# A change to a kernel

A Trainium2 kernel in raw Bass. Each change is traced through the code before it is run; then its result is given, and at the end why.

## The inputs

From the reference program:

~~~python
kernel_name = 'mk_prb_d2_jaxref_r8_cd4c79'
~~~

The reference program's inputs, by name, type and shape:

~~~text
L0_attn_x: float32 [4, 512, 128]
L0_attn_Wq: float32 [512, 128]
L0_attn_Wk: float32 [512, 128]
L0_attn_Wv: float32 [1024, 128]
L0_ffn_gate_w: float32 [128, 8]
L0_ffn_gate_b: float32 [8]
L0_ffn_w1: float32 [8, 128, 512]
L0_ffn_b1: float32 [8, 512]
L0_ffn_w2: float32 [8, 512, 128]
L0_ffn_b2: float32 [8, 128]
L1_attn_Wq: float32 [64, 128]
L1_attn_Wk: float32 [64, 128]
L1_attn_Wphi: float32 [64]
L1_attn_Wy_w: float32 [128, 128]
L1_attn_Wy_b: float32 [128]
L1_attn_We_w: float32 [128, 64]
L1_attn_We_b: float32 [128]
L1_ffn_gate_w: float32 [128, 8]
L1_ffn_gate_b: float32 [8]
L1_ffn_w1: float32 [8, 128, 256]
L1_ffn_b1: float32 [8, 256]
L1_ffn_w2: float32 [8, 128, 256]
L1_ffn_b2: float32 [8, 256]
L1_ffn_wg: float32 [8, 256, 256]
L1_ffn_bg: float32 [8, 256]
L1_ffn_w3: float32 [8, 256, 128]
L1_ffn_b3: float32 [8, 128]
~~~

## The kernel

This version passes the check below. Parts that the changes do not touch are left out, as marked.

~~~python
from contextlib import ExitStack
import math
import concourse.bass as bass
from concourse import mybir
F32 = mybir.dt.float32
BF16 = mybir.dt.bfloat16
F16 = mybir.dt.float16
U32 = mybir.dt.uint32
ALU = mybir.AluOpType
ACT = mybir.ActivationFunctionType
AX = mybir.AxisListType
P = 128
B, N, D = 4, 512, 128
TOK = B * N
NT = TOK // P
TB = N // P
H, R = 8, 64
E = 8
CAP = 80
# ... lines 20 to 23 left out
DFF = 256
GT = DFF // P
A = 64
BLK = 64
PAIRS = BLK // 2
QUADS = 4
GROUPS = PAIRS // QUADS
# ... lines 31 to 36 stand in the diff
    pass
class Chain:
    def __init__(self, eng, sem, base=0):
        self.eng, self.sem, self.base, self.n = eng, sem, base, 0
    def step(self, ins):
        self.n += 1
        ins.then_inc(self.sem, 1)
        return self.n
    def done(self, n=None):
        self.eng.wait_ge(self.sem, self.base + (self.n if n is None else n))
    def link(self, ins):
        self.step(ins)
        self.done()
def per_tile(ap, n):
    return ap.unsqueeze(2).to_broadcast([P, ap.shape[1], n])
def first_max(dve, chain, values, desc, top, tie, rank, mask):
    chain.link(dve.reduce_max(top, values, axis=AX.X))
    chain.link(dve.tensor_tensor(tie, values, per_tile(top, E), ALU.is_equal))
    chain.link(dve.tensor_tensor(tie, tie, desc, ALU.mult))
    chain.link(dve.reduce_max(rank, tie, axis=AX.X))
    chain.link(dve.tensor_tensor(mask, desc, per_tile(rank, E), ALU.is_equal))
def norm_scale(dve, chain, x, stats, mv, std, rstd, var_ready, std_ready):
# ... lines 59 to 64 left out
    dve.tensor_scalar(std, mv[:, :, 1], LN_EPS, None, ALU.add).then_inc(var_ready, 1)
    dve.wait_ge(std_ready, 1)
    chain.link(dve.reciprocal(rstd, std))
def layers_kernel(nc, x, wqk, wv, gate0_w, gate0_b, w1, b1, w2, b2,
                  a_wq, a_wk, a_phi, a_wy, a_wyb, a_we, a_web,
                  gate1_w, gate1_b, e_w1, e_b1, e_w2, e_b2, e_wg, e_bg, e_w3, e_b3, out):
    g = Memory()
    g.gate0_w, g.gate0_b, g.gate1_w, g.gate1_b = gate0_w, gate0_b, gate1_w, gate1_b
    g.wqk, g.wv, g.w1, g.b1, g.w2, g.b2 = wqk, wv, w1, b1, w2, b2
    g.a_wq, g.a_wk, g.a_phi, g.a_wy, g.a_wyb, g.a_we, g.a_web = a_wq, a_wk, a_phi, a_wy, a_wyb, a_we, a_web
    g.e_w1, g.e_b1, g.e_w2, g.e_b2, g.e_wg, g.e_bg, g.e_w3, g.e_b3 = e_w1, e_b1, e_w2, e_b2, e_wg, e_bg, e_w3, e_b3
    with ExitStack() as ctx:
        def sb(name, shape, dt=F32):
            return ctx.enter_context(nc.sbuf_tensor(name, shape, dt))
        g.x1 = sb("x1", [P, NT, D])
        g.xnT = sb("xnT", [P, TOK])
# ... lines 81 to 92 stand in the diff
                v = v.rearrange("p (a b) -> p a b", a=shape[0])
            elif len(shape) == 3:
                v = v.rearrange("p (a b c) -> p a b c", a=shape[0], b=shape[1])
            return v
        g.disp = nc.dram_tensor("disp", (SLOTS, D), F32, kind="Internal").ap()
        g.eout = nc.dram_tensor("eout", (SLOTS, D), F32, kind="Internal").ap()
        g.x_tiles = x.rearrange("b (t p) d -> p (b t) d", p=P)
        g.out_tiles = out.rearrange("b (t p) d -> p (b t) d", p=P)
        g.xn = take(NT, D)
        g.wqk_sb = take(H, P)
        g.wv_sb = take(H * D)
        g.w1_sb = take(E, F0)
        g.w2_sb = take(E, FT, D)
        g.b1_sb = take(E, FT)
        g.b2_sb = take(E, D)
        g.gathered = take(NT, D)
        with ExitStack() as routing:
            def scratch(name, shape, dt=F32):
                return routing.enter_context(nc.sbuf_tensor(name, shape, dt))
# ... lines 112 to 130 left out
def normalise_and_route(nc, g):
    with ExitStack() as ctx:
        def sb(name, shape, dt=F32):
            return ctx.enter_context(nc.sbuf_tensor(name, shape, dt))
        def sem(name):
            return ctx.enter_context(nc.semaphore(name))
# ... lines 137 to 151 left out
        psX = ctx.enter_context(nc.psum_tensor("psX", [P, 4, 512], F32))
        psL = ctx.enter_context(nc.psum_tensor("psL", [P, NT, E], F32))
# ... lines 154 to 158 left out
        logits_done, shifted, exp_done = sem("logits_done"), sem("shifted"), sem("exp_done")
        mask_ready, counts_done, places = sem("mask_ready"), sem("counts_done"), sem("places")
        zero_ready, zero_out, scattered = sem("zero_ready"), sem("zero_out"), sem("scattered")
        block = ctx.enter_context(nc.Block())
        @block.sync
        def _(sp):
            sp.dma_start(g.x1[:], g.x_tiles).then_inc(x_in, 16)
            sp.dma_start(gw[:], g.gate0_w).then_inc(gate_in, 16)
            sp.dma_start(g.gateb[:], g.gate0_b.partition_broadcast(P)).then_inc(gate_in, 16)
            sp.wait_ge(zero_ready, 1)
            sp.dma_start(g.disp.rearrange("(t p) d -> p t d", p=P),
                         zeros[:].rearrange("p (t d) -> p t d", t=ST)).then_inc(zero_out, 16)
            sp.dma_start(g.wqk_sb, g.wqk).then_inc(w_in, 16)
            sp.dma_start(g.wv_sb, g.wv).then_inc(w_in, 16)
            sp.dma_start(g.w1_sb, g.w1.rearrange("e d f -> d e f")).then_inc(w_in, 16)
            sp.dma_start(g.w2_sb.rearrange("p e t d -> p (e t) d"),
                         g.w2.rearrange("e (t p) d -> p (e t) d", p=P)).then_inc(w_in, 16)
            sp.dma_start(g.b1_sb, g.b1).then_inc(w_in, 16)
            sp.dma_start(g.b2_sb[0:1, :, :], g.b2.rearrange("(o e) d -> o e d", o=1)).then_inc(w_in, 16)
            sp.wait_ge(w_in, 96)
        @block.gpsimd
        def _(pool):
            pool.memset(g.ident[:], 0.0).then_inc(pool_made, 1)
            pool.memset(tri[:], 1.0).then_inc(pool_made, 1)
            pool.memset(ones[:], 1.0).then_inc(consts, 1)
            pool.memset(zeros[:], 0.0).then_inc(zero_ready, 1)
            pool.wait_ge(pool_made, 2)
            pool.affine_select(out=g.ident[:], in_=g.ident[:], compare_op=ALU.not_equal, fill=1.0,
                               base=0, pattern=[[-1, P]], channel_multiplier=1).then_inc(consts, 1)
            pool.affine_select(out=tri[:], in_=tri[:], compare_op=ALU.is_ge, fill=0.0,
                               base=0, pattern=[[1, P]], channel_multiplier=-1).then_inc(consts, 1)
            pool.iota(g.desc[:], pattern=[[0, NT], [-1, E]], base=E, channel_multiplier=0,
                      allow_small_or_imprecise_dtypes=True).then_inc(consts, 1)
            pool.iota(place0[:], pattern=[[0, NT], [CAP, E]], base=-1, channel_multiplier=0,
                      allow_small_or_imprecise_dtypes=True).then_inc(consts, 1)
            pool.iota(past[:], pattern=[[P, NT]], base=DROPPED, channel_multiplier=1,
                      allow_small_or_imprecise_dtypes=True).then_inc(consts, 1)
            pool.wait_ge(places, 2)
            pool.wait_ge(zero_out, 16)
            pool.wait_ge(xn_ready, NT)
            for t in range(NT):
                pool.indirect_dma_start(
                    g.disp, bass.IndirectOffsetOnAxis(ap=scatter_at[:, t:t + 1], axis=0),
                    g.xn[:, t, :], None, bounds_check=SLOTS - 1, oob_is_err=False).then_inc(scattered, 16)
            pool.wait_ge(scattered, 16 * NT)
        @block.scalar
        def _(act):
            act.wait_ge(var_ready, 1)
            act.activation(g.std[:], g.std[:], ACT.Sqrt).then_inc(std_ready, 1)
            for c in range(4):
                act.wait_ge(xT_done, c + 1)
                act.activation(g.xnT[:, c * 512:(c + 1) * 512], psX[:, c, :], ACT.Copy).then_inc(xT_kept, 1)
            act.wait_ge(shifted, 1)
            act.activation(ex[:], ex[:], ACT.Exp).then_inc(exp_done, 1)
        @block.vector
        def _(dve):
# ... lines 215 to 229 left out
            at = 0
            for k in (1, 2, 4, 8):
                chain.link(dve.tensor_copy(pre[:, 1 - at, 0:k], pre[:, at, 0:k]))
                chain.link(dve.tensor_tensor(pre[:, 1 - at, k:NT], pre[:, at, k:NT], pre[:, at, 0:NT - k], ALU.add))
                at = 1 - at
# ... lines 235 to 248 left out
            dve.wait_ge(exp_done, 1)
# ... lines 250 to 253 left out
        def _(pe):
            pe.wait_ge(consts, 6)
            for t in range(NT):
                pe.wait_ge(xn_ready, t + 1)
                ins = pe.transpose(psX[:, t // TB, (t % TB) * P:(t % TB + 1) * P], g.xn[:, t, :], g.ident[:])
                if t % TB == TB - 1:
                    ins.then_inc(xT_done, 1)
            pe.wait_ge(gate_in, 32)
            for t in range(NT):
                if t % TB == 0:
                    pe.wait_ge(xT_kept, t // TB + 1)
                ins = pe.matmul(psL[:, t, :], g.xnT[:, t * P:(t + 1) * P], gw[:], start=True, stop=True)
            ins.then_inc(logits_done, 1)
            pe.wait_ge(mask_ready, 1)
            pe.matmul(psC[:, 0].rearrange("p t e -> p (t e)"), tri[:], maskb[:].rearrange("p t e -> p (t e)"),
                      start=True, stop=True)
            pe.matmul(psC[:, 1].rearrange("p t e -> p (t e)"), ones[:], maskb[:].rearrange("p t e -> p (t e)"),
                      start=True, stop=True).then_inc(counts_done, 1)
def first_layer(nc, g, take):
    STEPS = H * TB
    with ExitStack() as ctx:
        def sem(name):
            return ctx.enter_context(nc.semaphore(name))
        xTb = take(N)
        V = take(TB, H * D)
        qT = take(2, N)
        kT = take(2, N)
        ex = take(3, N)
        pT = take(2, TB, N)
        rows = take(ST, D)
        rowsT = take(SLOTS)
        hT = take(2, FT, CAP)
        eo = take(E, D)
        oT = take(N)
# ... lines 288 to 290 left out
        rden = take(4)
        ps = ctx.enter_context(nc.psum_tensor("ps0", [P, 8, 512], F32))
        SB, TBK, PJ, AV = (0, 1, 2), (3, 4), 5, 6
        rows_in, prep, zeroed = sem("rows_in"), sem("prep"), sem("zeroed")
# ... lines 295 to 300 stand in the diff
        rden_ready, p_ready = sem("rden_ready"), sem("p_ready")
        pT_done, pT_kept, av_done = sem("pT_done"), sem("pT_kept"), sem("av_done")
        oT_kept, o_done, o_added = sem("oT_kept"), sem("o_done"), sem("o_added")
        block = ctx.enter_context(nc.Block())
        @block.sync
        def _(sp):
# ... lines 307 to 312 stand in the diff
            pool.memset(one_row[0:1, :], 1.0).then_inc(prep, 1)
            pool.memset(qT[R:P, :, :], 0.0).then_inc(zeroed, 1)
            pool.memset(kT[R:P, :, :], 0.0).then_inc(zeroed, 1)
            pool.wait_ge(eo_out, 16)
            for t in range(NT):
# ... lines 318 to 323 stand in the diff
            act.wait_ge(rowsT_done, 1)
            act.activation(rowsT[:, 0:512], ps[:, 0, :], ACT.Copy).then_inc(rowsT_kept, 1)
            act.activation(rowsT[:, 512:SLOTS], ps[:, 1, 0:SLOTS - 512], ACT.Copy).then_inc(rowsT_kept, 1)
            for e in range(E):
# ... lines 328 to 330 left out
                for f in range(FT):
                    act.activation(hT[:, e % 2, f, :], ps[:, 2 + e % 2, f * CAP:(f + 1) * CAP],
                                   ACT.Gelu_apprx_tanh, bias=g.b1_sb[:, e, f:f + 1]).then_inc(h_kept, 1)
            with act.Fori(0, B) as b:
                for j in range(2 * TB):
                    act.wait_ge(v_done, b * 2 * TB + j + 1)
                    if j % 2 == 0:
                        act.activation(V[:, j // 2, 0:512], ps[:, TBK[0], :], ACT.Copy).then_inc(v_kept, 1)
                    else:
                        act.activation(V[:, j // 2, 512:1024], ps[:, TBK[1], :], ACT.Copy).then_inc(v_kept, 1)
                def exp_step(s):
# ... lines 342 to 344 left out
                    act.activation(ex[:, s % 3, :], ps[:, SB[s % 3], :], ACT.Exp, bias=nmax[:, s % 4:s % 4 + 1],
                                   accum_out=den[:, s % 4:s % 4 + 1]).then_inc(exp_ready, 1)
                def keep_pT(s):
# ... lines 348 to 351 left out
                    act.activation(pT[:, h % 2, :, t * P:(t + 1) * P],
                                   ps[:, TBK[s % 2], :].rearrange("p (m n) -> p m n", m=TB),
                                   ACT.Copy).then_inc(pT_kept, 1)
# ... lines 355 to 361 left out
        def _(dve):
            for e in range(E):
                dve.wait_ge(eo_done, e + 1)
                dve.tensor_copy(eo[0:CAP, e, :], ps[0:CAP, 4 + e % 2, 0:D]).then_inc(eo_kept, 1)
            dve.sem_inc(o_added, 1)
            with dve.Fori(0, B) as b:
                dve.wait_ge(o_done, b + 1)
                dve.tensor_copy(xTb, g.xnT[:, bass.ds(b * N, N)]).then_inc(row_staged, 1)
                def keep_qk(h):
# ... lines 371 to 373 left out
                    dve.tensor_copy(qT[0:R, h % 2, :], ps[0:R, PJ, :]).then_inc(qk_kept, 1)
                    dve.tensor_copy(kT[0:R, h % 2, :], ps[R:P, PJ, :]).then_inc(qk_kept, 1)
                def max_step(s):
# ... lines 377 to 379 left out
                    dve.reduce_max(nmax[:, s % 4:s % 4 + 1], ps[:, SB[s % 3], :], axis=AX.X,
                                   negate=True).then_inc(nmax_ready, 1)
# ... lines 382 to 402 left out
        def _(pe):
            pe.wait_ge(rows_in, 16)
            for t in range(ST):
                ins = pe.transpose(ps[:, t // 4, (t % 4) * P:(t % 4 + 1) * P], rows[:, t, :], g.ident[:])
# ... lines 407 to 409 left out
            def up(e):
                if e >= 2:
                    pe.wait_ge(h_kept, FT * (e - 1))
                for f in range(FT):
                    ins = pe.matmul(ps[:, 2 + e % 2, f * CAP:(f + 1) * CAP], g.w1_sb[:, e, f * P:(f + 1) * P],
                                    rowsT[:, e * CAP:(e + 1) * CAP], start=True, stop=True)
                ins.then_inc(h_done, 1)
            def down(e):
# ... lines 418 to 421 left out
                for f in range(FT):
                    ins = pe.matmul(ps[0:CAP, 4 + e % 2, 0:D], hT[:, e % 2, f, :], g.w2_sb[:, e, f, :],
                                    start=False, stop=(f == FT - 1))
                ins.then_inc(eo_done, 1)
# ... lines 426 to 431 left out
            pe.wait_ge(zeroed, 2)
            pe.sem_inc(o_done, 1)
            with pe.Fori(0, B) as b:
                pe.wait_ge(row_staged, b + 1)
                pe.wait_ge(o_added, b + 1)
                for j in range(2 * TB):
                    if j >= 2:
                        pe.wait_ge(v_kept, b * 2 * TB + j - 1)
                    pe.matmul(ps[:, TBK[j % 2], :], xTb[:, (j // 2) * P:(j // 2 + 1) * P],
                              g.wv_sb[:, (j % 2) * 512:(j % 2 + 1) * 512], start=True, stop=True).then_inc(v_done, 1)
                def project(h):
                    if h >= 1:
                        pe.wait_ge(qk_kept, b * 2 * H + 2 * h)
                    pe.matmul(ps[:, PJ, :], g.wqk_sb[:, h, :], xTb, start=True, stop=True).then_inc(qk_done, 1)
# ... lines 446 to 453 left out
                def transpose_p(s):
# ... lines 455 to 457 left out
                    for m in range(TB):
                        ins = pe.transpose(ps[:, TBK[s % 2], m * P:(m + 1) * P], ex[:, s % 3, m * P:(m + 1) * P],
                                           g.ident[:])
                    ins.then_inc(pT_done, 1)
                def weigh(h):
                    pe.wait_ge(pT_kept, b * STEPS + (h + 1) * TB)
                    for m in range(TB):
                        ins = pe.matmul(ps[:, AV, :], V[:, m, h * D:(h + 1) * D], pT[:, h % 2, m, :],
                                        start=(h == 0 and m == 0), stop=(h == H - 1 and m == TB - 1))
                    ins.then_inc(av_done, 1)
                project(0)
                pe.wait_ge(v_kept, (b + 1) * 2 * TB)
# ... lines 470 to 477 left out
                transpose_p(STEPS - 2)
                transpose_p(STEPS - 1)
                weigh(H - 1)
                pe.wait_ge(oT_kept, b + 1)
# ... lines 482 to 487 stand in the diff
            return ctx.enter_context(nc.sbuf_tensor(name, shape, dt))
        def sem(name):
            return ctx.enter_context(nc.semaphore(name))
        xn = take(NT, D)
        shareT = take(TOK)
        gw = take(E)
        b3 = take(D)
        p1 = take(NT)
        p2 = take(NT)
        top2 = take(NT)
# ... lines 498 to 509 stand in the diff
            sp.dma_start(gw, g.gate1_w).then_inc(gate_in, 16)
            sp.dma_start(g.gateb[:], g.gate1_b.partition_broadcast(P)).then_inc(gate_in, 16)
            sp.dma_start(b3[0:E, :], g.e_b3).then_inc(gate_in, 16)
        @block.scalar
        def _(act):
            act.wait_ge(var_ready, 1)
            act.activation(g.std[:], g.std[:], ACT.Sqrt).then_inc(std_ready, 1)
# ... lines 517 to 524 stand in the diff
        @block.vector
        def _(dve):
            chain = Chain(dve, r_steps)
            for t in range(NT):
                chain.step(dve.scalar_tensor_tensor(g.x1[:, t, :], g.gathered[:, t, :], g.coef[:, t:t + 1],
                                                    g.x1[:, t, :], ALU.mult, ALU.add))
            chain.done()
            norm_scale(dve, chain, g.x1, g.stats, g.mv, g.std[:], g.rstd[:], var_ready, std_ready)
# ... lines 533 to 544 stand in the diff
            chain.link(dve.tensor_tensor(p2, p2, p1, ALU.mult))
# ... lines 546 to 551 stand in the diff
                dve.tensor_tensor(xr, xr, psX[:, c, :].rearrange("p (t d) -> p t d", t=TB), ALU.add).then_inc(b3_added, 1)
        @block.tensor
        def _(pe):
            for t in range(NT):
                pe.wait_ge(xn_ready, t + 1)
                ins = pe.transpose(psX[:, t // TB, (t % TB) * P:(t % TB + 1) * P], xn[:, t, :], g.ident[:])
                if t % TB == TB - 1:
                    ins.then_inc(xT_done, 1)
            pe.wait_ge(gate_in, 48)
            for t in range(NT):
                if t % TB == 0:
# ... lines 563 to 568 stand in the diff
            ins.then_inc(shareT_done, 1)
            pe.wait_ge(shareT_kept, 1)
            for t in range(NT):
                ins = pe.matmul(psX[:, t // TB, (t % TB) * P:(t % TB + 1) * P], shareT[0:E, t * P:(t + 1) * P],
                                b3[0:E, :], start=True, stop=True)
                if t % TB == TB - 1:
                    ins.then_inc(b3_done, 1)
def second_layer(nc, g, sb):
    x1, xnT, ident = g.x1, g.xnT, g.ident
    share = g.share[:].rearrange("p t e -> p (t e)")
    MB = TOK // BLK
    BB = N // BLK
# ... lines 581 to 611 stand in the diff
        w3 = sb("w3e", [P, GT * D])
        left = sb("left", [P, GT, N])
        z = sb("z", [P, GT, N])
        s = sb("s", [P, GT, N])
        ps = ctx.enter_context(nc.psum_tensor("ps2", [P, 8, 512], F32))
# ... lines 617 to 629 stand in the diff
        bc_done, reduced, placed = sem("bc_done"), sem("reduced"), sem("placed")
        exT_done, exT_kept = sem("exT_done"), sem("exT_kept")
        o_done, fin_steps, fin_ready, out_done = sem("o2_done"), sem("fin_steps"), sem("fin_ready"), sem("out_done")
        w12_in, wg_in, w3_in = sem("w12_in"), sem("wg_in"), sem("w3_in")
# ... lines 634 to 720 stand in the diff
        def behind(m, j, gg, lag):
            if gg >= lag:
                return m + 2, j, gg - lag, 2
            return m + 1, 1 - j, gg - lag + GROUPS, 1
        FEATURES_AHEAD = 2 * (PAIRS - sum(ON_DVE))
# ... lines 726 to 730 left out
        def slot_parts(m):
            return m // BB, m * PAIRS
        with nc.Block() as block:
            @block.vector
            def _(dve):
                def feature(m, j, gg, c, ahead=False):
                    if ahead or c < ON_DVE[gg]:
                        b, pair0 = slot_parts(m)
                        dve.tensor_scalar(feat[:, j, QUADS * gg + c, :], kT[:, bass.ds(b * N, N)],
                                          q2[:, bass.ds(pair0 + GROUPS * c + gg, 1)], 0.0,
                                          ALU.add, ALU.max).then_inc(feat_ready, 1)
                def largest(m, j):
                    dve.wait_ge(s_done, m + 1)
                    dve.reduce_max(nmax[:, j:j + 1], psS, axis=AX.X, negate=True).then_inc(max_ready, 1)
                    dve.wait_ge(max_ready, m + 1)
                    dve.tensor_scalar(shift[:, j:j + 1], nmax[:, j:j + 1], EX_LIFT * math.log(2.0), None,
                                      ALU.add).then_inc(shift_ready, 1)
                def reduce_pair(m, j, gg, c):
                    k = QUADS * gg + c
                    dve.wait_ge(bc_done, m * PAIRS + k + 1)
# ... lines 751 to 753 left out
                def finish(m, part):
# ... lines 755 to 757 left out
                    else:
                        dve.wait_ge(fin_steps, m * 4 + part)
                    if part == 0:
                        dve.tensor_scalar(den[:, 0:1], psO[:, D:DV], EPS_DEN * 2.0 ** EX_LIFT, None,
                                          ALU.add).then_inc(fin_steps, 1)
                    elif part == 1:
                        dve.reciprocal(den[:, 0:1], den[:, 0:1]).then_inc(fin_steps, 1)
                    elif part == 2:
                        dve.tensor_tensor(den[:, 1:2], den[:, 0:1], psO[:, D:DV], ALU.mult).then_inc(fin_steps, 1)
                    elif part == 3:
                        dve.scalar_tensor_tensor(row, bias_out[:], den[:, 1:2], row, ALU.mult, ALU.add).then_inc(fin_steps, 1)
                    else:
                        dve.scalar_tensor_tensor(row, psO[:, 0:D], den[:, 0:1], row, ALU.mult, ALU.add).then_inc(fin_ready, 1)
                def product(m, f, first=False):
                    dve.wait_ge(right_done, m * GT + f + 1)
                    dve.wait_ge(left_kept, m * GT + f + 1)
                    if not first:
                        dve.wait_ge(gate_done, m * GT)
                    dve.scalar_tensor_tensor(z[:, f, :], psX, b2[:, f, bass.ds(m % E, 1)], left[:, f, :],
                                             ALU.add, ALU.mult).then_inc(z_ready, 1)
# ... lines 778 to 829 left out
            def _(act):
# ... lines 831 to 853 left out
                def keep_exT(m, j, warm=True):
# ... lines 855 to 857 left out
                    act.activation(exT[:, j, :, j * BLK:(j + 1) * BLK].rearrange("p t (c r) -> p t c r", c=QUADS),
                                   psT.rearrange("p (t c r) -> p t c r", t=TB, c=QUADS)[:, :, :, 0:16],
                                   ACT.Copy).then_inc(exT_kept, 1)
                def keep_left(m, f, first=False):
                    act.wait_ge(left_done, m * GT + f + 1)
                    if not first:
                        act.wait_ge(z_ready, m * GT - GT + f + 1)
                    act.sem_inc(act_passed, 1)
                    act.activation(left[:, f, :], psY, ACT.Identity, bias=b1[:, f, bass.ds(m % E, 1)]).then_inc(left_kept, 1)
                def silu(m, first=False):
                    if not first:
                        act.wait_ge(y_done, m)
                    for f in range(GT):
                        act.wait_ge(gate_done, m * GT + f + 1)
                        act.sem_inc(act_passed, 1)
                        act.activation(s[:, f, :], (psZ, psX)[f], ACT.Silu,
                                       bias=bg[:, f, bass.ds(m % E, 1)]).then_inc(s_ready, 1)
# ... lines 875 to 892 left out
                for n in range(2 * GROUPS):
                    roots(n // GROUPS, n // GROUPS, n % GROUPS, ahead=True)
                    if n == GROUPS + AHEAD_EXP[1]:
                        exponentials(0, 0, before=0)
                        keep_left(0, 0, first=True)
                    if n == GROUPS + AHEAD_EXP[1] + 5:
# ... lines 899 to 903 left out
            @block.gpsimd
            def _(pool):
                def split(m, j, before=2):
                    pool.wait_ge(exh_ready, m + 1)
                    if before:
                        pool.wait_ge(spread_ready, m)
                    if before == 2:
                        pool.wait_ge(placed, 2 * (m - 1))
# ... lines 912 to 918 stand in the diff
                    pool.wait_ge(reduced, (m + 1) * PAIRS)
                    if warm:
                        pool.wait_ge(o_done, m - 1)
                    v = sumsT[:, j, j * BLK:(j + 1) * BLK].rearrange("p (c g h) -> p g c h", c=QUADS, h=2)
                    for h in range(2):
                        if h:
                            pool.wait_ge(placed, 2 * m + 1)
                        else:
                            pool.wait_ge(spread_ready, last_split)
                        pool.sem_inc(pool_passed, 1)
                        pool.tensor_copy(v[h * A:(h + 1) * A, :, :, h], sums[h * A:(h + 1) * A, j]).then_inc(placed, 1)
                def tile(t, first=False, last=False):
                    for j in range(2):
                        m = t * 2 + j
                        if not (last and j == 1):
                            split(m + 1, 1 - j, before=1 if first and j == 0 else 2)
                        place(m, j, m + 1 if last and j == 1 else m + 2, warm=not first)
                split(0, 0, before=0)
                tile(0, first=True)
                with pool.Fori(1, NT - 1) as t:
                    tile(t)
                tile(NT - 1, last=True)
            @block.tensor
            def _(pe):
                def scores(m, j, gg, first=False):
                    pe.wait_ge(e_ready, m * GROUPS + gg + 1)
                    if gg == 0 and not first:
                        pe.wait_ge(exh_ready, m)
                    for c in range(QUADS):
                        ins = pe.matmul(psS[32 * c:32 * (c + 1), :], phi_cols[:, gg, :],
                                        feat[:, j, QUADS * gg + c, :], start=(gg == 0), stop=(gg == GROUPS - 1))
                    if gg == GROUPS - 1:
                        ins.then_inc(s_done, 1)
                def broadcast(m, j, gg, c, warm=True):
                    k = QUADS * gg + c
                    if warm or k >= BANKS:
                        before = k - BANKS if k >= BANKS else k + PAIRS // BANKS * BANKS - PAIRS
                        before = before - BANKS if before >= 0 and k < BANKS else before
                        pe.wait_ge(reduced, m * PAIRS + before + 1)
                    pe.matmul(psB[:, k % BANKS, :], sel[:, gg, c, :], spread[:, j, :], start=True,
                              stop=True).then_inc(bc_done, 1)
                def transpose_ex(m, j, first=False):
# ... lines 961 to 963 left out
                    for i in range(TB):
                        ins = pe.transpose(psT[:, i * P:(i + 1) * P], ex[:, j, i * P:(i + 1) * P], ident[:])
                    ins.then_inc(exT_done, 1)
# ... lines 967 to 995 left out
                def gate(m, f, half):
# ... lines 997 to 999 left out
                    ins = pe.matmul((psZ, psX)[f], wg[:, half * DFF + f * P:half * DFF + (f + 1) * P], z[:, half, :],
# ... lines 1001 to 1003 left out
                def down(m, half, last=False):
# ... lines 1005 to 1009 left out
                    for i in (2 * half, 2 * half + 1):
                        for f in range(GT):
                            ins = pe.matmul(psY[:, i * D:(i + 1) * D], s[:, f, i * P:(i + 1) * P],
# ... lines 1013 to 1062 left out
            def _(sp):
                def load_up(e):
                    sp.dma_start(w1[:], g.e_w1[bass.ds(e, 1), :, :].rearrange("e d f -> (e d) f")).then_inc(w12_in, 16)
                    sp.dma_start(w2[:], g.e_w2[bass.ds(e, 1), :, :].rearrange("e d f -> (e d) f")).then_inc(w12_in, 16)
                def load_gate(e):
                    sp.dma_start(wg[:].rearrange("p (t n) -> p t n", t=GT),
                                 g.e_wg[bass.ds(e, 1), :, :].rearrange("e (t p) n -> p (e t) n", p=P)).then_inc(wg_in, 16)
                def load_down(e):
                    sp.dma_start(w3[:].rearrange("p (t n) -> p t n", t=GT),
                                 g.e_w3[bass.ds(e, 1), :, :].rearrange("e (t p) n -> p (e t) n", p=P)).then_inc(w3_in, 16)
                load_up(0)
                load_gate(0)
                load_down(0)
                with sp.Fori(1, MB) as u:
                    sp.wait_ge(right_done, u * GT)
                    load_up(u % E)
                    sp.wait_ge(gate_done, u * GT)
                    load_gate(u % E)
                    sp.wait_ge(y_done, u)
                    load_down(u % E)
                for b in range(B):
                    sp.wait_ge(fin_ready, (b + 1) * BB)
                    sp.wait_ge(y_added, (b + 1) * BB * TB)
                    sp.dma_start(g.out_tiles[:, b * TB:(b + 1) * TB, :], x1[:, b * TB:(b + 1) * TB, :]).then_inc(out_done, 16)
                sp.wait_ge(out_done, 16 * B)
# ... lines 1088 to 1127 left out
~~~

## The check

Each version is built for the chip and then run in the instruction-level simulator with its race detector on. The run must end, and the outputs must be finite and agree with the reference within bounds. A version can fail by a data race, a semaphore race, a deadlock, NaN or inf, wrong values, a read of memory that it has not written, or a refusal by the build. The simulator fills memory that was never written with NaN and refuses most reads of bytes that still belong to an earlier tile.

## Change 1, to the kernel above

~~~diff
--- before.py
+++ after.py
@@ -31,6 +31,7 @@
 LN_EPS = 1e-5
 EPS_RHO = 1e-8
 EPS_DEN = 1e-9
+DV = D + 1
 EX_LIFT = 15
 DROPPED = 4096
 class Memory:
@@ -81,12 +82,27 @@
         g.ident = sb("ident", [P, P])
         g.share = sb("share", [P, NT, E])
         g.arena = sb("arena", [P, 2 * PAIRS * N])
+        g.kT2 = sb("kT2", [P, TOK])
+        g.q2 = sb("q2", [P, TOK // 2])
+        g.V2 = sb("V2", [P, NT, DV])
+        g.phi_cols = sb("phi_cols", [P, GROUPS, 32])
+        g.sel = sb("sel", [P, GROUPS, QUADS, P], F16)
+        g.weT = sb("weT", [P, DV])
+        g.bias_out = sb("bias_out", [P, D])
+        g.split_by = sb("split_by", [P, 1])
+        g.eps = sb("eps", [P, 1])
+        g.exT = sb("exT", [P, 2, TB, P])
+        g.sumsT = sb("sumsT", [P, 2, P])
+        g.b1e, g.b2e, g.bge = sb("b1e", [P, GT, E]), sb("b2e", [P, GT, E]), sb("bge", [P, GT, E])
+        tail = g.arena[:, 2 * PAIRS * N - 6 * P - 8:]
+        g.wq, g.wk, g.wy, g.wyb, g.web, g.rho = (tail[:, i * P:(i + 1) * P] for i in range(6))
+        g.phi, g.mask_c = tail[:, 6 * P:6 * P + 1], tail[:, 6 * P + 4:6 * P + 4 + QUADS]
         g.taken = 0
         def take(*shape, dt=F32):
             n = math.prod(shape) * (4 if dt in (F32, U32) else 2) // 4
             v = g.arena[:, g.taken:g.taken + n]
             g.taken += n
-            assert g.taken <= 2 * PAIRS * N
+            assert g.taken <= 2 * PAIRS * N - 6 * P - 8
             if dt != F32:
                 v = v.bitcast(dt)
             if len(shape) == 2:
@@ -295,6 +311,7 @@
         rowsT_done, rowsT_kept = sem("rowsT_done"), sem("rowsT_kept")
         h_done, h_kept, eo_done, eo_kept = sem("h_done"), sem("h_kept"), sem("eo_done"), sem("eo_kept")
         eo_out, gathered_in = sem("eo_out"), sem("gathered_in")
+        small_in, c2_made, c2_prep = sem("small_in"), sem("c2_made"), sem("c2_prep")
         row_staged, v_done, v_kept = sem("row_staged"), sem("v_done"), sem("v_kept")
         qk_done, qk_kept = sem("qk_done"), sem("qk_kept")
         s_done, nmax_ready, exp_ready = sem("s_done"), sem("nmax_ready"), sem("exp_ready")
@@ -307,6 +324,12 @@
             sp.dma_start(rows, g.disp.rearrange("(t p) d -> p t d", p=P)).then_inc(rows_in, 16)
             sp.wait_ge(eo_kept, E)
             sp.dma_start(g.eout.rearrange("(e c) d -> c e d", c=CAP), eo[0:CAP, :, :]).then_inc(eo_out, 16)
+            small = ((g.wq, g.a_wq), (g.wk, g.a_wk), (g.wy, g.a_wy), (g.wyb, g.a_wyb.partition_broadcast(P)),
+                     (g.web, g.a_web.partition_broadcast(P)), (g.phi, g.a_phi), (g.weT[:, 0:D], g.a_we),
+                     (g.b1e[:], g.e_b1), (g.b2e[:], g.e_b2), (g.bge[:], g.e_bg))
+            for v, src in small:
+                sp.dma_start(v, src).then_inc(small_in, 16)
+            sp.wait_ge(small_in, 16 * len(small))
             sp.wait_ge(eo_out, 16)
         @block.gpsimd
         def _(pool):
@@ -318,6 +341,8 @@
                 pool.indirect_dma_start(
                     g.gathered[:, t, :], None, g.eout,
                     bass.IndirectOffsetOnAxis(ap=g.gather_at[:, t:t + 1], axis=0)).then_inc(gathered_in, 16)
+            pool.wait_ge(zeroed, 2)
+            prepare_constants(pool, g, c2_made, c2_prep)
             pool.wait_ge(gathered_in, 16 * NT)
         @block.scalar
         def _(act):
@@ -482,6 +507,32 @@
                 for t in range(TB):
                     ins = pe.transpose(ps[:, TBK[0], t * P:(t + 1) * P], oT[:, t * P:(t + 1) * P], g.ident[:])
                 ins.then_inc(o_done, 1)
+def prepare_constants(pool, g, made, prep):
+    pool.memset(g.sel[:], 0.0).then_inc(made, 1)
+    pool.memset(g.mask_c, 1.0).then_inc(made, 1)
+    pool.memset(g.phi_cols[:], 0.0)
+    pool.memset(g.weT[:, D:DV], 0.0)
+    pool.memset(g.V2[:, :, D:DV], 1.0)
+    pool.memset(g.sumsT[:], 0.0)
+    pool.memset(g.exT[:], 0.0)
+    pool.memset(g.eps[:], EPS_RHO)
+    pool.memset(g.rho, -math.sqrt(EPS_RHO))
+    pool.wait_ge(made, 2)
+    v = g.sel[:].rearrange("p g c (h a) -> p g c h a", h=2)
+    for gg in range(GROUPS):
+        for half in range(2):
+            if half:
+                pool.wait_ge(prep, gg + 1)
+            ins = pool.affine_select(out=v[:, gg], in_=v[:, gg], compare_op=ALU.not_equal, fill=1.0,
+                                     base=-2 * gg - 16 * half, pattern=[[-32, QUADS], [-1, 2], [0, A]],
+                                     channel_multiplier=1)
+            if not half:
+                ins.then_inc(prep, 1)
+    pool.affine_select(out=g.mask_c, in_=g.mask_c, compare_op=ALU.is_ge, fill=0.0, base=-16,
+                       pattern=[[-32, QUADS]], channel_multiplier=1).then_inc(made, 1)
+    pool.wait_ge(made, 3)
+    pool.affine_select(out=g.mask_c, in_=g.mask_c, compare_op=ALU.is_ge, fill=0.0, base=31,
+                       pattern=[[32, QUADS]], channel_multiplier=-1)
 def second_route(nc, g, take):
     with ExitStack() as ctx:
         def sb(name, shape, dt=F32):
@@ -498,12 +549,16 @@
         term = take(NT, E)
         psX = ctx.enter_context(nc.psum_tensor("psX1", [P, 4, 512], F32))
         psL = ctx.enter_context(nc.psum_tensor("psL1", [P, NT, E], F32))
+        psP = ctx.enter_context(nc.psum_tensor("psP1", [P, 3, 512], F32))
         gate_in, r_steps = sem("gate1_in"), sem("r_steps")
         var_ready, std_ready = sem("var1_ready"), sem("std1_ready")
         xn_ready, xT_done, xT_kept = sem("xn1_ready"), sem("xT1_done"), sem("xT1_kept")
         logits_done, gap_ready, exp_done = sem("logits1_done"), sem("gap_ready"), sem("exp1_done")
         share_ready, shareT_done, shareT_kept = sem("share_ready"), sem("shareT_done"), sem("shareT_kept")
         b3_done, b3_added = sem("b3_done"), sem("b3_added")
+        q_done, k_done, v_done, q_kept, k_kept, v_kept = (sem("q2_done"), sem("k2_done"), sem("v2_done"),
+                                                          sem("q2_kept"), sem("k2_kept"), sem("v2_kept"))
+        bias_done, const_steps = sem("bias_done"), sem("const_steps")
         block = ctx.enter_context(nc.Block())
         @block.sync
         def _(sp):
@@ -517,8 +572,17 @@
             for c in range(4):
                 act.wait_ge(xT_done, c + 1)
                 act.activation(g.xnT[:, c * 512:(c + 1) * 512], psX[:, c, :], ACT.Copy).then_inc(xT_kept, 1)
-            act.wait_ge(gap_ready, 1)
-            act.activation(p2, p2, ACT.Exp).then_inc(exp_done, 1)
+            qv = psP[:, 0, :].rearrange("p (n h) -> p n h", h=2)
+            for c in range(B):
+                act.wait_ge(q_done, c + 1)
+                for h in range(2):
+                    act.activation(g.q2[h * A:(h + 1) * A, c * N // 2:(c + 1) * N // 2],
+                                   qv[h * A:(h + 1) * A, :, h], ACT.Copy).then_inc(q_kept, 1)
+                act.wait_ge(k_done, c + 1)
+                act.activation(g.kT2[:, c * N:(c + 1) * N], psP[:, 1, :], ACT.Copy).then_inc(k_kept, 1)
+                if c == 1:
+                    act.wait_ge(gap_ready, 1)
+                    act.activation(p2, p2, ACT.Exp).then_inc(exp_done, 1)
             act.wait_ge(shareT_done, 1)
             act.activation(shareT[0:E, :].rearrange("p (c n) -> p c n", c=4), psX[0:E, :, :],
                            ACT.Copy).then_inc(shareT_kept, 1)
@@ -533,12 +597,25 @@
             for t in range(NT):
                 dve.tensor_scalar(xn[:, t, :], g.x1[:, t, :], g.mv[:, t, 0:1], g.rstd[:, t:t + 1],
                                   ALU.subtract, ALU.mult).then_inc(xn_ready, 1)
+            def keep_values(c):
+                dve.wait_ge(v_done, c + 1)
+                dve.tensor_tensor(g.V2[:, c * TB:(c + 1) * TB, 0:D], psP[:, 2, :].rearrange("p (t d) -> p t d", t=TB),
+                                  g.wyb.unsqueeze(1).to_broadcast([P, TB, D]), ALU.add).then_inc(v_kept, 1)
+            flat = g.phi_cols[:].rearrange("p g n -> p (g n)")
+            for h in range(2):
+                for d in range(2):
+                    at = 16 * d + h
+                    col = flat[h * A:(h + 1) * A, at:at + 34 * (GROUPS - 1) + 1:34]
+                    dve.tensor_copy(col, g.phi[h * A:(h + 1) * A, :].to_broadcast([A, GROUPS])).then_inc(const_steps, 1)
+            dve.tensor_reduce(g.split_by[:], g.mask_c, axis=AX.X, op=ALU.add, negate=True).then_inc(const_steps, 1)
             dve.wait_ge(logits_done, 1)
             chain.link(dve.tensor_tensor(g.lg[:], psL[:], g.gateb[:].unsqueeze(1).to_broadcast([P, NT, E]), ALU.add))
             first_max(dve, chain, g.lg[:], g.desc[:], g.top[:], g.tie[:], g.rank[:], g.mask1[:])
+            keep_values(0)
             chain.link(dve.scalar_tensor_tensor(g.lg[:], g.mask1[:], -1e30, g.lg[:], ALU.mult, ALU.add))
             first_max(dve, chain, g.lg[:], g.desc[:], top2, g.tie[:], g.rank[:], g.mask2[:])
             dve.tensor_tensor(p2, top2, g.top[:], ALU.subtract).then_inc(gap_ready, 1)
+            keep_values(1)
             dve.wait_ge(exp_done, 1)
             chain.link(dve.tensor_scalar(p1, p2, 1.0, None, ALU.add))
             chain.link(dve.reciprocal(p1, p1))
@@ -546,6 +623,10 @@
             chain.link(dve.tensor_tensor(term, g.mask1[:], per_tile(p1, E), ALU.mult))
             chain.link(dve.tensor_tensor(g.mask2[:], g.mask2[:], per_tile(p2, E), ALU.mult))
             dve.tensor_tensor(g.share[:], term, g.mask2[:], ALU.add).then_inc(share_ready, 1)
+            keep_values(2)
+            keep_values(3)
+            dve.wait_ge(bias_done, 1)
+            dve.tensor_tensor(g.bias_out[:], psP[:, 0, 0:D], g.web, ALU.add).then_inc(const_steps, 1)
             for c in range(4):
                 dve.wait_ge(b3_done, c + 1)
                 xr = g.x1[:, c * TB:(c + 1) * TB, :]
@@ -563,6 +644,23 @@
                     pe.wait_ge(xT_kept, t // TB + 1)
                 ins = pe.matmul(psL[:, t, :], g.xnT[:, t * P:(t + 1) * P], gw, start=True, stop=True)
             ins.then_inc(logits_done, 1)
+            for c in range(B):
+                xc = g.xnT[:, c * N:(c + 1) * N]
+                if c:
+                    pe.wait_ge(q_kept, 2 * c)
+                pe.matmul(psP[:, 0, :], g.wq, xc, start=True, stop=True).then_inc(q_done, 1)
+                if c:
+                    pe.wait_ge(k_kept, c)
+                pe.matmul(psP[:, 1, :], g.wk, xc, start=True, stop=True).then_inc(k_done, 1)
+                if c:
+                    pe.wait_ge(v_kept, c)
+                for i in range(TB):
+                    t = c * TB + i
+                    ins = pe.matmul(psP[:, 2, i * D:(i + 1) * D], g.xnT[:, t * P:(t + 1) * P], g.wy,
+                                    start=True, stop=True)
+                ins.then_inc(v_done, 1)
+            pe.wait_ge(q_kept, 2 * B)
+            pe.matmul(psP[:, 0, 0:D], g.rho[0:A, :], g.weT[0:A, 0:D], start=True, stop=True).then_inc(bias_done, 1)
             pe.wait_ge(share_ready, 1)
             for t in range(NT):
                 ins = pe.transpose(psX[0:E, t // TB, (t % TB) * P:(t % TB + 1) * P], g.share[:, t, :], g.ident[:])
@@ -581,31 +679,21 @@
     ON_ACT = [2, 2, 2, 2, 1, 1, 2, 1]
     ON_DVE = [QUADS - n for n in ON_ACT]
     BANKS = 3
-    DV = D + 1
     with ExitStack() as ctx:
         def sem(name):
             return ctx.enter_context(nc.semaphore(name))
         feat = g.arena[:].rearrange("p (s k n) -> p s k n", s=2, k=PAIRS)
-        kT = sb("kT2", [P, TOK])
-        q2 = sb("q2", [P, TOK // 2])
-        V = sb("V2", [P, NT, DV])
-        phi_cols = sb("phi_cols", [P, GROUPS, 32])
-        sel = sb("sel", [P, GROUPS, QUADS, P], F16)
-        weT = sb("weT", [P, DV])
-        bias_out = sb("bias_out", [P, D])
-        split_by = sb("split_by", [P, 1])
-        eps = sb("eps", [P, 1])
+        kT, q2, V, exT, sumsT, sel, weT = g.kT2, g.q2, g.V2, g.exT, g.sumsT, g.sel, g.weT
+        phi_cols, bias_out, eps = g.phi_cols, g.bias_out, g.eps
+        b1, b2, bg = g.b1e, g.b2e, g.bge
         ex = sb("ex2", [P, 2, N])
         exh = sb("exh", [P, N], F16)
         part = sb("part", [P, N], F16)
         spread = sb("spread", [P, 2, N], F16)
-        exT = sb("exT", [P, 2, TB, P])
         nmax = sb("nmax2", [P, 2])
         shift = sb("shift", [P, 2])
         sums = sb("sums", [P, 2, GROUPS, QUADS])
-        sumsT = sb("sumsT", [P, 2, P])
         den = sb("den2", [P, 2])
-        b1, b2, bg = sb("b1e", [P, GT, E]), sb("b2e", [P, GT, E]), sb("bge", [P, GT, E])
         w1 = sb("w1e", [P, DFF])
         w2 = sb("w2e", [P, DFF])
         wg = sb("wge", [P, GT * DFF])
@@ -617,13 +705,6 @@
         psS, psB = ps[:, 0, :], ps[:, 2:5, :]
         psT = psO = ps[:, 5, :]
         psX, psY, psZ = ps[:, 6, :], ps[:, 7, :], ps[:, 1, :]
-        wq, wk = feat[:, 1, 0, 0:P], feat[:, 1, 0, P:2 * P]
-        wy, wyb = feat[:, 1, 0, 2 * P:3 * P], feat[:, 1, 0, 3 * P:4 * P]
-        web, phi = feat[:, 1, 1, 0:D], feat[:, 1, 1, D:D + 1]
-        rho = feat[:, 1, 2, 0:P]
-        mask_c = feat[:, 1, 3, 0:QUADS]
-        w2_in, c2_made, c2_ready, prep = sem("w2_in"), sem("c2_made"), sem("c2_ready"), sem("prep2")
-        pq_done, pq_kept = sem("pq_done"), sem("pq_kept")
         feat_ready, act_feat, e_ready = sem("feat_ready"), sem("act_feat"), sem("e_ready")
         s_done, max_ready, shift_ready = sem("s2_done"), sem("max_ready"), sem("shift_ready")
         ex_ready, exh_ready, split_step, spread_ready = sem("ex_ready"), sem("exh_ready"), sem("split_step"), sem("spread_ready")
@@ -634,87 +715,6 @@
         left_done, right_done, left_kept, z_ready = sem("left_done"), sem("right_done"), sem("left_kept"), sem("z_ready")
         gate_done, s_ready, y_done, y_added = sem("gate_done"), sem("s_ready"), sem("y_done"), sem("y_added")
         act_passed, pool_passed = sem("act_passed"), sem("pool_passed")
-        with nc.Block() as block:
-            @block.sync
-            def _(sp):
-                sp.dma_start(wq, g.a_wq).then_inc(w2_in, 16)
-                sp.dma_start(wk, g.a_wk).then_inc(w2_in, 16)
-                sp.dma_start(wy, g.a_wy).then_inc(w2_in, 16)
-                sp.dma_start(wyb, g.a_wyb.partition_broadcast(P)).then_inc(w2_in, 16)
-                sp.dma_start(web, g.a_web.partition_broadcast(P)).then_inc(w2_in, 16)
-                sp.dma_start(phi, g.a_phi).then_inc(w2_in, 16)
-                sp.dma_start(weT[:, 0:D], g.a_we).then_inc(w2_in, 16)
-                for v, src in ((b1, g.e_b1), (b2, g.e_b2), (bg, g.e_bg)):
-                    sp.dma_start(v[:], src).then_inc(w2_in, 16)
-                sp.wait_ge(w2_in, 10 * 16)
-            @block.gpsimd
-            def _(pool):
-                pool.memset(sel[:], 0.0).then_inc(c2_made, 1)
-                pool.memset(mask_c, 1.0).then_inc(c2_made, 1)
-                pool.memset(phi_cols[:], 0.0).then_inc(c2_ready, 1)
-                pool.memset(weT[:, D:DV], 0.0).then_inc(c2_ready, 1)
-                pool.memset(V[:, :, D:DV], 1.0).then_inc(c2_ready, 1)
-                pool.memset(sumsT[:], 0.0).then_inc(c2_ready, 1)
-                pool.memset(exT[:], 0.0).then_inc(c2_ready, 1)
-                pool.memset(eps[:], EPS_RHO).then_inc(c2_ready, 1)
-                pool.memset(rho, -math.sqrt(EPS_RHO)).then_inc(c2_ready, 1)
-                pool.wait_ge(c2_made, 2)
-                v = sel[:].rearrange("p g c (h a) -> p g c h a", h=2)
-                for gg in range(GROUPS):
-                    for half in range(2):
-                        if half:
-                            pool.wait_ge(prep, gg + 1)
-                        ins = pool.affine_select(out=v[:, gg], in_=v[:, gg], compare_op=ALU.not_equal, fill=1.0,
-                                                 base=-2 * gg - 16 * half, pattern=[[-32, QUADS], [-1, 2], [0, A]],
-                                                 channel_multiplier=1)
-                        ins.then_inc(c2_ready if half else prep, 1)
-                pool.affine_select(out=mask_c, in_=mask_c, compare_op=ALU.is_ge, fill=0.0, base=-16,
-                                   pattern=[[-32, QUADS]], channel_multiplier=1).then_inc(c2_made, 1)
-                pool.wait_ge(c2_made, 3)
-                pool.affine_select(out=mask_c, in_=mask_c, compare_op=ALU.is_ge, fill=0.0, base=31,
-                                   pattern=[[32, QUADS]], channel_multiplier=-1).then_inc(c2_ready, 1)
-            CONSTS = 7 + GROUPS + 1
-            @block.vector
-            def _(dve):
-                dve.wait_ge(w2_in, 10 * 16)
-                dve.wait_ge(c2_ready, CONSTS)
-                flat = phi_cols[:].rearrange("p g n -> p (g n)")
-                for h in range(2):
-                    for d in range(2):
-                        at = 16 * d + h
-                        col = flat[h * A:(h + 1) * A, at:at + 34 * (GROUPS - 1) + 1:34]
-                        dve.tensor_copy(col, phi[h * A:(h + 1) * A, :].to_broadcast([A, GROUPS])).then_inc(pq_kept, 1)
-                dve.tensor_reduce(split_by[:], mask_c, axis=AX.X, op=ALU.add, negate=True).then_inc(pq_kept, 1)
-                n = 0
-                for c in range(B):
-                    dve.wait_ge(pq_done, 3 * c + 1)
-                    qv = ps[:, 0, :].rearrange("p (n h) -> p n h", h=2)
-                    for h in range(2):
-                        dve.tensor_copy(q2[h * A:(h + 1) * A, c * N // 2:(c + 1) * N // 2],
-                                        qv[h * A:(h + 1) * A, :, h]).then_inc(pq_kept, 1)
-                    dve.wait_ge(pq_done, 3 * c + 2)
-                    dve.tensor_copy(kT[:, c * N:(c + 1) * N], ps[:, 1, :]).then_inc(pq_kept, 1)
-                    dve.wait_ge(pq_done, 3 * c + 3)
-                    dve.tensor_tensor(V[:, c * TB:(c + 1) * TB, 0:D], ps[:, 2 + c, :].rearrange("p (t d) -> p t d", t=TB),
-                                      wyb.unsqueeze(1).to_broadcast([P, TB, D]), ALU.add).then_inc(pq_kept, 1)
-                dve.wait_ge(pq_done, 3 * B + 1)
-                dve.tensor_tensor(bias_out[:], ps[:, 6, 0:D], web, ALU.add).then_inc(pq_kept, 1)
-            @block.tensor
-            def _(pe):
-                pe.wait_ge(w2_in, 10 * 16)
-                pe.wait_ge(c2_ready, CONSTS)
-                for c in range(B):
-                    if c:
-                        pe.wait_ge(pq_kept, 5 + 4 * c)
-                    xc = xnT[:, c * N:(c + 1) * N]
-                    pe.matmul(ps[:, 0, :], wq, xc, start=True, stop=True).then_inc(pq_done, 1)
-                    pe.matmul(ps[:, 1, :], wk, xc, start=True, stop=True).then_inc(pq_done, 1)
-                    for i in range(TB):
-                        t = c * TB + i
-                        ins = pe.matmul(ps[:, 2 + c, i * D:(i + 1) * D], xnT[:, t * P:(t + 1) * P], wy,
-                                        start=True, stop=True)
-                    ins.then_inc(pq_done, 1)
-                pe.matmul(ps[:, 6, 0:D], rho[0:A, :], weT[0:A, 0:D], start=True, stop=True).then_inc(pq_done, 1)
         FEATURE_LAG = 1
         SCORES_AT = {(6, 2): 0, (7, 0): 1, (7, 2): 2, (0, 0): 3, (0, 2): 4, (1, 0): 5, (2, 2): 6, (3, 2): 7}
         LEFT_AT, EXT_AT = (7, 1), 7
@@ -912,7 +912,7 @@
                     if before == 2:
                         pool.wait_ge(bc_done, (m - 1) * PAIRS)
                     pool.sem_inc(pool_passed, 1)
-                    pool.tensor_scalar(part[:], exh[:], split_by[:], None, ALU.mult).then_inc(split_step, 1)
+                    pool.tensor_scalar(part[:], exh[:], g.split_by[:], None, ALU.mult).then_inc(split_step, 1)
                     pool.wait_ge(split_step, m + 1)
                     pool.tensor_tensor(spread[:, j, :], part[:], ex[:, j, :], ALU.add).then_inc(spread_ready, 1)
                 def place(m, j, last_split, warm=True):
~~~

### Trace

1. The hunks, in order.
- `DV = D + 1` becomes a module constant.
- `layers_kernel` allocates kT2, q2, V2, phi_cols, sel, weT, bias_out, split_by, eps, exT, sumsT and b1e/b2e/bge early. It carves an arena tail for wq, wk, wy, wyb, web, rho, phi and mask_c, and tightens the `take` assert.
- `first_layer` gains small_in, c2_made and c2_prep, ten DMAs on sync, and a call to `prepare_constants` on gpsimd.
- `prepare_constants` is new.
- `second_route` gains psP (3 banks), eight semaphores, projections on PE, copies on ACT, and V2, phi_cols, split_by and bias_out work on DVE.
- `second_layer` loses its allocations, its arena views and its whole first block; `split` reads `g.split_by`.

2. Tail geometry. The arena is 2·32·512 = 32768 words. The tail starts at 32768 - 776 = 31992. Six views of 128 fill 0..767, phi is word 768, and mask_c is 772..775. Nothing overlaps, and the last word is 32767. Every `take` now ends at or below 31992, so wqk_sb, V, pT, xn and shareT stay clear.

3. Does the tighter assert fire? F0, FT and three takes in `first_layer` are left out. The printed takes of known size are: outer 2048+1024+1024+1024+2048 = 7168, and inner 512+4096+1024+1024+1536+4096+640+640+1024+512+4 = 15108, together 22276. FT terms add 8·128·FT twice (if F0 = 128·FT), 8·FT and 160·FT, or 2216·FT. FT = 4 gives 8864, total 31140, leaving 852 words for a row of ones and small statistics. The total cannot be closed from the print, and no printed line exceeds the bound.

4. SBUF. The early tensors take about 36 KiB: kT2 8192, q2 4096, V2 8256, sel 8192, exT 4096, and the rest about 3.5 KiB. During routing they stand beside the arena (128 KiB), x1 and xnT (16 KiB) and ident/share (1 KiB), about 181 KiB before scratch. The routing buffers are left out of the print, and are likely small. In `second_layer` the same tensors existed before under local allocation, so its peak is unchanged. The Trainium skill's SBUF page gives about 208 KiB usable, and the routing phase stays well inside.

5. PSUM in `second_route`. psX uses 4 banks, psL 16·8·4 = 512 bytes, and psP 3 banks. With a bank for psL that makes 8. Could psP start in psL's bank? The print does not show how the raw allocator aligns, and the verdict cannot rest on that. The space itself suffices.

6. Constants on gpsimd. Sel and mask_c memsets raise made to 2, and `pool.wait_ge(made, 2)` meets exactly those. For gg = 0, half 0 raises prep to 1 and half 1 waits for 1; gg = 4 waits for 5; gg = 7 waits for 8. Each wait sees only increments already issued, so the count is exact. The first mask_c select raises made to 3, and the second waits for 3. The sel slices of different gg are disjoint.

7. Several memsets, every half-1 select and the last mask select carry no increment. Is their data ordered for `second_route`? They are read only in a later `nc.Block`. The `b3_added` increments have no waiter in `second_route`, yet x1 is read in the following block, so block exit is what orders completed work there. The memset of `weT[:, D:DV]` and the DMA to `weT[:, 0:D]` touch different columns, as do V2's column D and its columns 0..D-1.

8. Small DMAs. There are ten, each adding 16, and `sp.wait_ge(small_in, 16 * len(small))` waits for 160, the full count. Per the Trainium skill's DMA page only the full count says all data landed; here it does. Destinations are the tail or persistent tensors, which nothing in `first_layer` uses. Sync issues them after `eo_kept`, and no other engine in the block waits on them, so no cycle arises.

9. DVE constants. phi_cols at = 17 ends at 17+238 = 255 of 256 columns. g.phi was landed by step 8 and phi_cols zeroed in the earlier block. split_by reduces [P,4] to [P,1], and its input was finished in the earlier block.

10. PE/ACT/DVE counts in the projections.
- c = 0: PE writes psP banks 0, 1, 2 without waits and they are fresh. ACT makes q_kept 2 and k_kept 1; `keep_values(0)` makes v_kept 1.
- c = 1: PE waits q_kept 2, k_kept 1, v_kept 1. All are reachable, since DVE runs `keep_values(0)` right after the first `first_max`.
- c = 3: PE waits q_kept 6, k_kept 3, v_kept 3. The last needs `keep_values(2)`, which follows share.

11. Does that close a cycle? ACT at c = 1 waits gap_ready, issued by DVE before `keep_values(1)`. DVE then needs v_done 2, for which PE needs only q_kept 2, k_kept 1 and v_kept 1. Then exp_done 1 comes from ACT after q_done 2 and k_done 2, already issued by PE. DVE reaches share without needing PE c = 3, then performs `keep_values(2)`, freeing c = 3. No cycle.

12. The tail of the queue. PE waits q_kept 8, writes `psP[:, 0, 0:D]` and raises bias_done before it waits share_ready. DVE then makes bias_out, and goes on to b3_done, which needs PE transposes and ACT's shareT_kept. ACT reaches shareT_done after its c loop, with q_done 4 and k_done 4 available. It closes.

13. Bank sharing. Each psP bank has one reader: ACT on 0 and 1, DVE on 2, and DVE on 0 only after q_kept 8 and bias_done. The rewrites wait on the matching kept count. The four value matmuls each use start=True on disjoint columns; the Trainium skill's PSUM page says that clears bits and not data, and none accumulates afterwards, so all survive.

14. xnT is read by the projections after PE has passed xT_kept 4 in the logits loop. ACT copies keep partitions 0..63 and 64..127 in place, and `[:, :, h]` has 256 elements against q2's 256. ACT may read PSUM and write SBUF. DVE's V2 and bias adds have one PSUM input each.

15. The deleted block took the waits for weights and constants with it. Their users now sit one or more blocks later. The feat writes over the tail come after `second_route` has ended, and weT, eps, sel, exT and sumsT are outside the arena. b1, b2 and bg stay tensor handles, so their uses match.

16. Forecast. No fault emerges. The riskiest new access is PE's rewrite of psP while DVE is busy in the routing chain; `pe.wait_ge(v_kept, c)` closes it, and step 11 shows it cannot lock. The unseen allocator alignment and take sizes leave a small residual risk of refusal.

Verdict before the run: it passes the check (chance of passing: 87 in 100).

### Result

The version passed the check.

## Why change 1 passed

A near version failed with a data race:

~~~text
RaceCondition: Serialization hazard (Pool instruction with Q7 core 0 writing SBUF partitions 64-79 then Pool instruction with Q7 core 4 writing SBUF partitions 64-79): the earlier instruction is Pool instruction #33 and engine Pool is only synchronized with Pool instructions through #31 when the current instruction issues; two Q7 cores both reading, or both writing, the same 16 SBUF partitions at the same time can corrupt data and hang the Pool engine (seen on trn2 hardware). Make the Pool engine wait for the earlier instruction's completion before it issues the current one.
Earlier instruction:
[cut]
~~~

From that version to this one:

~~~diff
--- before.py
+++ after.py
@@ -342,4 +342,5 @@
                     g.gathered[:, t, :], None, g.eout,
                     bass.IndirectOffsetOnAxis(ap=g.gather_at[:, t:t + 1], axis=0)).then_inc(gathered_in, 16)
+            pool.wait_ge(zeroed, 2)
             prepare_constants(pool, g, c2_made, c2_prep)
             pool.wait_ge(gathered_in, 16 * NT)
~~~

The easiest place to break is the Pool queue in `first_layer`. `pool.memset(qT[R:P, :, :], 0.0)` and the same memset on `kT` start at partition 64, so Q7 core 0 writes partitions 64-79. `prepare_constants` opens with `pool.memset(g.sel[:], 0.0)`, which starts at partition 0, so core 4 writes 64-79. The bytes differ, but the 16 partitions are the same.

The rule comes from the message: two Q7 cores must not both write the same 16 SBUF partitions at once. The Trainium skill's GPSIMD page adds that a core starts the next Pool instruction without waiting for the others.

`pool.wait_ge(zeroed, 2)` holds back the call until both memsets are complete. The two versions differ only in that line. Without it, the printed waits before the call, such as `pool.wait_ge(eo_out, 16)`, follow from DVE, PE and DMA work that no printed line ties to `zeroed`; PE waits for `zeroed` only later. The message says Pool is synchronized through #31 and the earlier instruction is #33. The pair is cut off; likely #31 is the `one_row` memset, #33 the `kT` memset, and the later instruction the memset of `g.sel`.

The message reports the hazard as seen on trn2 hardware. This kernel on a chip: not run.

The trace in hindsight. The forecast was right. The recount confirms 776 tail words, 22276 fixed words, 31140 with FT = 4, and column 255.

No step treats the deciding risk. Step 1 lists the call to `prepare_constants` but not the added `pool.wait_ge(zeroed, 2)`. Steps 6 and 7 check increments and later readers, not which Q7 cores the neighbouring memsets use. Step 16 names the `psP` rewrite as the riskiest access; its counts hold, but the near version broke elsewhere.

Step 3 rested on left-out takes and a guessed FT, and step 5 on unprinted allocator alignment. The pass settles both for the build, and settles the cycle question of steps 10 to 12 in the simulator.

To carry over. When work is appended to a Pool queue, compare the start partitions of its operands with those of earlier Pool instructions still in flight. Where different Q7 cores would write the same 16 partitions, look for a Pool wait on the earlier completion, even if the bytes are disjoint.
